# A change to a kernel

A Trainium2 kernel in Tile. Each change is traced through the code before it is run; then its result is given, and at the end why.

## The inputs

From the reference program:

~~~python
kernel_name = 'mk_gnn_ffn_d2_gnn_r8_2027c5'
~~~

The reference program's inputs, by name, type and shape:

~~~text
x: float32 [1250, 512]
src: int32 [41250]
dst: int32 [41250]
L0_gnn_wc: float32 [512, 512]
L0_gnn_wn: float32 [512, 512]
L0_gnn_bias: float32 [512]
L0_ffn_ln_g: float32 [512]
L0_ffn_ln_b: float32 [512]
L0_ffn_Wq: float32 [512, 512]
L0_ffn_Wk: float32 [512, 512]
L0_ffn_Wv: float32 [512, 512]
L0_ffn_Wo: float32 [512, 512]
L0_ffn_qn_g: float32 [64]
L0_ffn_kn_g: float32 [64]
L0_ffn_gate_W: float32 [512, 8]
L0_ffn_gate_b: float32 [8]
L0_ffn_W1: float32 [8, 512, 256]
L0_ffn_b1: float32 [8, 256]
L0_ffn_W2: float32 [8, 256, 512]
L0_ffn_b2: float32 [8, 512]
L1_gnn_W_self: float32 [512, 512]
L1_gnn_W_neigh: float32 [512, 512]
L1_gnn_bias: float32 [512]
L1_gnn_gamma: float32 [512]
L1_gnn_beta: float32 [512]
L1_ffn_pos_w: float32 [512, 1, 3]
L1_ffn_pos_b: float32 [512]
L1_ffn_qkv_w: float32 [1536, 512]
L1_ffn_qkv_b: float32 [1536]
L1_ffn_wo_w: float32 [512, 512]
L1_ffn_wo_b: float32 [512]
~~~

## The kernel

This version passes the check below.

~~~python
from contextlib import ExitStack
import concourse.bass as bass
import concourse.tile as tile
from concourse import bass_isa, mybir
from concourse._compat import with_exitstack
from concourse.bass import ds
from concourse.masks import make_identity
F32 = mybir.dt.float32
F16 = mybir.dt.float16
U16 = mybir.dt.uint16
I32 = mybir.dt.int32
AF = mybir.ActivationFunctionType
ALU = mybir.AluOpType
AX = mybir.AxisListType
N = 1250
P = 125
T = N // P
D = 512
K = D // 128
H = 8
DH = D // H
E = 8
FF = 256
NE = 41250
NCK = NE // P
GC = 10
G = NCK // GC
TOPK = 16
CHUNKS = ((0, 4), (4, 8), (8, 10))
EPS = 1e-5
LOWEST = -3.0e38
@with_exitstack
def tile_gnn_ffn_d2(ctx: ExitStack, tc: tile.TileContext, a: dict, out: bass.AP):
    nc = tc.nc
    PSUM = bass.MemoryType.PSUM
    const = ctx.enter_context(tc.tile_pool(name="const", bufs=1))
    keep = ctx.enter_context(tc.tile_pool(name="keep", bufs=1))
    wpool = ctx.enter_context(tc.tile_pool(name="wpool", bufs=3))
    work = ctx.enter_context(tc.tile_pool(name="work", bufs=2))
    def span(t0, t1):
        return slice(t0 * P, t1 * P)
    def load_w(w, name):
        t = wpool.tile([128, K, D], F32, tag="w", name=name)
        nc.sync.dma_start(t, w.rearrange("(k p) f -> p k f", p=128))
        return t
    def load_expert(e):
        t = wpool.tile([128, 2 * K * FF], F32, tag="w", name=f"we{e}")
        w1 = t[:, : K * FF].rearrange("p (k f) -> p k f", k=K)
        w2 = t[:, K * FF :].rearrange("p (f d) -> p f d", f=FF // 128)
        nc.sync.dma_start(w1, a["W1"][e].rearrange("(k p) f -> p k f", p=128))
        nc.sync.dma_start(w2, a["W2"][e].rearrange("(f p) d -> p f d", p=128))
        return w1, w2
    def row(v, name, n=D):
        t = const.tile([P, n], F32, name=name)
        nc.scalar.dma_start(t, bass.AP(tensor=v.tensor, offset=v.offset, ap=[[0, P], [1, n]]))
        return t
    def cols(v, name):
        t = const.tile(list(v.shape), F32, name=name)
        nc.scalar.dma_start(t, v)
        return t
    X = keep.tile([P, T, D], F32, name="X")
    ATu = keep.tile([P, T, N], U16, name="ATu")
    atf_pool = tc.tile_pool(name="atf", bufs=1)
    atf = atf_pool.__enter__()
    AT = atf.tile([P, T, N], F32, name="AT")
    with (
        tc.tile_pool(name="edges", bufs=1) as ix,
        tc.tile_pool(name="onehot", bufs=4) as oh,
        tc.tile_pool(name="ps_adj", bufs=2, space=PSUM) as ps_adj,
    ):
        dst_gi = ix.tile([G, GC * P], I32, name="dst_gi")
        dst_i = ix.tile([P, NCK], I32, name="dst_i")
        src_i = ix.tile([P, NCK], I32, name="src_i")
        nc.sync.dma_start(dst_gi, a["dst_g"])
        nc.scalar.dma_start(dst_i, a["dst_c"])
        nc.scalar.dma_start(src_i, a["src_c"])
        for h in range(2):
            s = slice(h * T // 2, (h + 1) * T // 2)
            nc.sync.dma_start(X[:, s, :], a["x"].rearrange("(t p) d -> p t d", p=P)[:, s, :])
        w_c = load_w(a["wc"], "w_c")
        w_n = load_w(a["wn"], "w_n")
        w_q = load_w(a["Wq"], "w_q")
        bias0 = row(a["bias0"], "bias0")
        ln_g = cols(a["ln_g"], "ln_g")
        ln_b = cols(a["ln_b"], "ln_b")
        qn_g = cols(a["qn_g"], "qn_g")
        kn_g = cols(a["kn_g"], "kn_g")
        gate_w = cols(a["gate_W"], "gate_w")
        gate_b = row(a["gate_b"], "gate_b", E)
        b1 = cols(a["b1"], "b1")
        b2 = cols(a["b2"], "b2")
        bias1 = row(a["bias1"], "bias1")
        gamma = row(a["gamma"], "gamma")
        beta1 = row(a["beta"], "beta1")
        pos_w = cols(a["pos_w"], "pos_w")
        pos_b = cols(a["pos_b"], "pos_b")
        qk_b = cols(a["qk_b"], "qk_b")
        v_b = row(a["v_b"], "v_b")
        wo_b = row(a["wo_b"], "wo_b")
        ident = const.tile([128, 128], F32, name="ident")
        make_identity(nc, ident)
        ones = const.tile([P, 1], F32, name="ones")
        nc.vector.memset(ones, 1.0)
        causal = const.tile([P, P], F32, name="causal")
        nc.gpsimd.memset(causal, 0.0)
        nc.gpsimd.affine_select(
            out=causal, in_=causal, compare_op=ALU.is_ge, fill=LOWEST, base=0,
            pattern=[[-1, P]], channel_multiplier=1,
        )
        ids = ix.tile([P, N], F16, name="ids")
        nc.gpsimd.iota(ids, pattern=[[1, N]], base=0, channel_multiplier=0,
                       allow_small_or_imprecise_dtypes=True)
        low = ix.tile([G, T], F32, name="low")
        nc.gpsimd.iota(low, pattern=[[P, T]], base=0, channel_multiplier=0,
                       allow_small_or_imprecise_dtypes=True)
        g_end = ix.tile([G, 1], F32, name="g_end")
        nc.gpsimd.iota(g_end, pattern=[[0, 1]], base=GC, channel_multiplier=GC,
                       allow_small_or_imprecise_dtypes=True)
        dst_gf = ix.tile([G, GC * P], F32, name="dst_gf")
        nc.vector.tensor_copy(dst_gf, dst_gi)
        d_min = ix.tile([G, 1], F32, name="d_min")
        d_max = ix.tile([G, 1], F32, name="d_max")
        nc.vector.tensor_reduce(d_min, dst_gf, AX.X, ALU.min)
        nc.vector.tensor_reduce(d_max, dst_gf, AX.X, ALU.max)
        dst_f = ix.tile([P, NCK], F32, name="dst_f")
        src_f = ix.tile([P, NCK], F32, name="src_f")
        nc.vector.tensor_copy(dst_f, dst_i)
        nc.vector.tensor_copy(src_f, src_i)
        live = ix.tile([G, T], F32, name="live")
        below = ix.tile([G, T], F32, name="below")
        nc.vector.tensor_scalar(live, low, d_max, None, op0=ALU.is_le)
        nc.vector.tensor_scalar(below, low, float(P), d_min, op0=ALU.add, op1=ALU.is_gt)
        nc.vector.tensor_mul(live, live, below)
        g_rest = ix.tile([G, 1], F32, name="g_rest")
        nc.vector.tensor_scalar(g_rest, g_end, -1.0, float(NCK + GC), op0=ALU.mult, op1=ALU.add)
        marks = ix.tile([G, 2, T], F32, name="marks")
        nc.vector.tensor_scalar(marks[:, 0, :], live, g_rest, None, op0=ALU.mult)
        nc.vector.tensor_scalar(marks[:, 1, :], live, g_end, None, op0=ALU.mult)
        tops = ix.tile([G, 2, T], F32, name="tops")
        nc.gpsimd.partition_all_reduce(tops, marks, G, bass_isa.ReduceOp.max)
        first = ix.tile([1, T], F32, name="first")
        nc.vector.tensor_scalar(first, tops[0:1, 0, :], -1.0, float(NCK), op0=ALU.mult, op1=ALU.add)
        limits = ix.tile([1, 2, T], I32, name="limits")
        nc.vector.tensor_tensor(limits[:, 0, :], first, tops[0:1, 1, :], ALU.min)
        nc.vector.tensor_copy(limits[:, 1, :], tops[0:1, 1, :])
        zero = ix.tile([P, 4 * P], F16, name="zero")
        nc.vector.memset(zero, 0.0)
        for m in range(T):
            begin = nc.values_load(limits[0:1, 0, m : m + 1], min_val=0, max_val=NCK - GC)
            end = nc.values_load(limits[0:1, 1, m : m + 1], min_val=0, max_val=NCK)
            acc = [ps_adj.tile([P, 512], F32, name=f"acc{j}") for j in range(3)]
            for j, (t0, t1) in enumerate(CHUNKS):
                n = (t1 - t0) * P
                nc.tensor.matmul(acc[j][:, :n], zero[:, :P], zero[:, :n], start=True, stop=False)
            with tc.For_i(begin, end, GC) as c_any:
                c0 = nc.s_assert_within(c_any, 0, NCK - GC)
                for c in range(GC):
                    d_hot = oh.tile([P, P], F16, name="d_hot")
                    s_hot = oh.tile([P, N], F16, name="s_hot")
                    nc.vector.tensor_scalar(d_hot, ids[:, span(m, m + 1)], dst_f[:, ds(c0 + c, 1)],
                                            None, op0=ALU.is_equal)
                    nc.vector.tensor_scalar(s_hot, ids, src_f[:, ds(c0 + c, 1)],
                                            None, op0=ALU.is_equal)
                    for j, (t0, t1) in enumerate(CHUNKS):
                        nc.tensor.matmul(acc[j][:, : (t1 - t0) * P], d_hot, s_hot[:, span(t0, t1)],
                                         start=False, stop=False)
            for j, (t0, t1) in enumerate(CHUNKS):
                n = (t1 - t0) * P
                nc.tensor.matmul(acc[j][:, :n], zero[:, :P], zero[:, :n], start=False, stop=True)
                nc.scalar.copy(AT[:, m, span(t0, t1)], acc[j][:, :n])
            nc.gpsimd.tensor_copy(ATu[:, m, :], AT[:, m, :])
    psum = ctx.enter_context(tc.tile_pool(name="psum", bufs=3, space=PSUM))
    def ps_mm():
        return psum.tile([128, 512], F32, tag="mm", name="ps_mm")
    def ps_tp():
        return psum.tile([128, 512], F32, tag="tp", name="ps_tp", bufs=2)
    def ps_o():
        return psum.tile([128, 512], F32, tag="o", name="ps_o", bufs=2)
    def ps_sm():
        return psum.tile([128, 512], F32, tag="sm", name="ps_sm", bufs=1)
    def norm(dest, x):
        st = work.tile([P, 6], F32, name="st")
        mv = work.tile([P, 2], F32, name="mv")
        rs = work.tile([P, 1], F32, name="rs")
        nc.vector.bn_stats(st, x)
        nc.vector.bn_aggr(mv, st)
        nc.vector.tensor_scalar(rs, mv[:, 1:2], EPS, None, op0=ALU.add)
        nc.vector.reciprocal(rs, rs)
        nc.scalar.sqrt(rs, rs)
        nc.vector.tensor_scalar(dest, x, mv[:, 0:1], rs, op0=ALU.subtract, op1=ALU.mult)
    def transposed(x):
        ps = ps_tp()
        for k in range(K):
            nc.tensor.transpose(ps[:, k * P : (k + 1) * P], x[:, k * 128 : (k + 1) * 128], ident[:P, :P])
        return ps[:, : K * P].rearrange("p (k n) -> p k n", k=K)
    def product(ps, xT, t, w):
        for k in range(K):
            nc.tensor.matmul(ps, xT[:, k, span(t, t + 1)], w[:, k, :], start=(k == 0), stop=(k == K - 1))
    with tc.tile_pool(name="g0", bufs=1) as g0:
        hT = g0.tile([128, K, N], F32, name="hT")
        nb = g0.tile([P, T, D], F32, name="nb")
        for t in range(T):
            h = work.tile([P, D], F32, name="h")
            norm(h, X[:, t, :])
            nc.gpsimd.tensor_add(X[:, t, :], X[:, t, :], bias0)
            nc.scalar.copy(hT[:, :, span(t, t + 1)], transposed(h))
            ps = ps_mm()
            product(ps[:P], hT, t, w_n)
            nc.scalar.copy(nb[:, t, :], ps[:P])
        for t in range(T):
            cnt = ps_sm()
            for d in range(T):
                nc.tensor.matmul(cnt[:P, :1], AT[:, d, span(t, t + 1)], ones, start=(d == 0), stop=(d == T - 1))
            rc = work.tile([P, 1], F32, name="rc")
            nc.vector.reciprocal(rc, cnt[:P, :1])
            own = ps_mm()
            product(own[:P], hT, t, w_c)
            agg = ps_o()
            for d in range(T):
                nc.tensor.matmul(agg[:P], AT[:, d, span(t, t + 1)], nb[:, d, :], start=(d == 0), stop=(d == T - 1))
            u = work.tile([P, D], F32, name="u")
            nc.vector.tensor_add(u, X[:, t, :], own[:P])
            nc.vector.scalar_tensor_tensor(X[:, t, :], agg[:P], rc, u, op0=ALU.mult, op1=ALU.add)
    atf_pool.__exit__(None, None, None)
    def attention_out(o, sums, t):
        r = work.tile([P, H], F32, name="r")
        nc.vector.reciprocal(r, sums)
        o_sb = work.tile([P, H, DH], F32, tag="heads", name="o_sb")
        nc.vector.tensor_mul(o_sb, o[:P].rearrange("p (h d) -> p h d", h=H),
                             r[:, :, None].to_broadcast([P, H, DH]))
        oT = work.tile([128, K, P], F32, tag="xT4", name="oT")
        nc.scalar.copy(oT, transposed(o_sb.rearrange("p h d -> p (h d)")))
        return oT
    def weighted_values(o, h, probs, V, n_tiles, ap):
        pT = ap.tile([P, T, P], F32, name="pT")
        for t0 in range(0, n_tiles, 4):
            t1 = min(t0 + 4, n_tiles)
            ps = ps_tp()
            for t in range(t0, t1):
                nc.tensor.transpose(ps[:P, span(t - t0, t - t0 + 1)], probs[:, span(t, t + 1)], ident[:P, :P])
            nc.scalar.copy(pT[:, t0:t1, :], ps[:P, : (t1 - t0) * P].rearrange("p (t n) -> p t n", n=P))
        for t in range(n_tiles):
            nc.tensor.matmul(o[:P, h * DH : (h + 1) * DH], pT[:, t, :], V[:, t, h * DH : (h + 1) * DH],
                             start=(t == 0), stop=(t == n_tiles - 1))
    def attend(scores, values, finish):
        steps = [(i, h) for i in range(T) for h in range(H)]
        made = {steps[0]: scores(*steps[0])}
        for n, (i, h) in enumerate(steps):
            if n + 1 < len(steps):
                made[steps[n + 1]] = scores(*steps[n + 1])
            values(i, h, made.pop((i, h)))
            if h == H - 1:
                finish(i)
    w_k = load_w(a["Wk"], "w_k")
    w_v = load_w(a["Wv"], "w_v")
    y_pool = tc.tile_pool(name="y0", bufs=1)
    y0 = y_pool.__enter__()
    yT = y0.tile([128, K, N], F32, name="yT")
    with tc.tile_pool(name="qkv0", bufs=1) as qkv0:
        qT = qkv0.tile([128, K, N], F32, name="qT")
        kT = qkv0.tile([128, K, N], F32, name="kT")
        V = qkv0.tile([P, T, D], F32, name="V")
        for t in range(T):
            h = work.tile([P, D], F32, name="h")
            norm(h, X[:, t, :])
            h2 = work.tile([P, D], F32, name="u")
            norm(h2, h)
            hT = work.tile([128, K, P], F32, tag="xT4", name="hT_t")
            ps = transposed(h2)
            for k in range(K):
                nc.scalar.activation(hT[:, k, :], ps[:, k, :], AF.Identity,
                                     bias=ln_b[:, k : k + 1], scale=ln_g[:, k : k + 1])
            for w, g, dest in ((w_q, qn_g, qT), (w_k, kn_g, kT)):
                ps = ps_mm()
                product(ps[:P], hT, 0, w)
                sq = work.tile([P, D], F32, name="sq")
                nc.scalar.square(sq, ps[:P])
                ss = work.tile([P, H], F32, name="ss")
                nc.vector.tensor_reduce(ss, sq.rearrange("p (h d) -> p h d", h=H), AX.X, ALU.add)
                nc.vector.tensor_scalar(ss, ss, 1e-12, None, op0=ALU.add)
                nc.vector.reciprocal(ss, ss)
                nc.scalar.sqrt(ss, ss)
                xn = work.tile([P, H, DH], F32, tag="heads", name="xn")
                nc.vector.tensor_mul(xn, ps[:P].rearrange("p (h d) -> p h d", h=H),
                                     ss[:, :, None].to_broadcast([P, H, DH]))
                nc.vector.tensor_scalar(dest[:, :, span(t, t + 1)], transposed(xn.rearrange("p h d -> p (h d)")),
                                        g, 1.0 if dest is qT else float(DH) ** 0.5, op0=ALU.mult, op1=ALU.mult)
            ps = ps_mm()
            product(ps[:P], hT, 0, w_v)
            nc.scalar.copy(V[:, t, :], ps[:P])
        w_o = load_w(a["Wo"], "w_o")
        experts = {0: load_expert(0), 1: load_expert(1)}
        with tc.tile_pool(name="att0", bufs=2) as at0:
            row_state = {}
            def scores0(i, h):
                if h == 0:
                    sums = work.tile([P, H], F32, name="sums")
                    row_state[i] = (ps_o(), sums)
                sums = row_state[i][1]
                j, b = h // 2, h % 2 * DH
                n = (i + 1) * P
                s = at0.tile([P, N], F32, name="s")
                for t0 in range(0, i + 1, 4):
                    t1 = min(t0 + 4, i + 1)
                    ps = ps_mm()
                    nc.tensor.matmul(ps[:P, : (t1 - t0) * P], qT[b : b + DH, j, span(i, i + 1)],
                                     kT[b : b + DH, j, span(t0, t1)], start=True, stop=True)
                    if t1 == i + 1:
                        if t1 - 1 > t0:
                            nc.scalar.copy(s[:, span(t0, i)], ps[:P, : (i - t0) * P])
                        nc.vector.tensor_add(s[:, span(i, i + 1)], ps[:P, span(i - t0, i - t0 + 1)], causal)
                    else:
                        nc.scalar.copy(s[:, span(t0, t1)], ps[:P, : (t1 - t0) * P])
                nm = at0.tile([P, 1], F32, name="nm")
                nc.vector.tensor_reduce(nm, s[:, :n], AX.X, ALU.max, negate=True)
                nc.scalar.activation(s[:, :n], s[:, :n], AF.Exp, bias=nm, accum_out=sums[:, h : h + 1])
                return s
            def values0(i, h, probs):
                weighted_values(row_state[i][0], h, probs, V, i + 1, at0)
            def finish0(i):
                oT = attention_out(*row_state.pop(i), i)
                ps = ps_sm()
                for f in range(K):
                    for k in range(K):
                        nc.tensor.matmul(ps[:, f * P : (f + 1) * P], w_o[:, k, f * 128 : (f + 1) * 128],
                                         oT[:, k, :], start=(k == 0), stop=(k == K - 1))
                nc.vector.tensor_copy(yT[:, :, span(i, i + 1)], ps[:, : K * P].rearrange("p (k n) -> p k n", k=K))
            attend(scores0, values0, finish0)
    with tc.tile_pool(name="moe", bufs=2) as moe:
        gate = moe.tile([P, T, E], F32, name="gate", bufs=1)
        for t in range(T):
            ps = ps_sm()
            for k in range(K):
                nc.tensor.matmul(ps[:P, :E], yT[:, k, span(t, t + 1)], gate_w[:, k, :],
                                 start=(k == 0), stop=(k == K - 1))
            g = moe.tile([P, E], F32, name="g")
            nc.vector.tensor_add(g, ps[:P, :E], gate_b)
            nm = moe.tile([P, 1], F32, name="nm")
            nc.vector.tensor_reduce(nm, g, AX.X, ALU.max, negate=True)
            total = moe.tile([P, 1], F32, name="total")
            nc.scalar.activation(g, g, AF.Exp, bias=nm, accum_out=total)
            nc.vector.reciprocal(total, total)
            nc.vector.tensor_scalar(gate[:, t, :], g, total, None, op0=ALU.mult)
            ps = ps_tp()
            nc.tensor.transpose(ps[:E, :P], gate[:, t, :], ident[:P, :P])
            gT = moe.tile([E, P], F32, name="gT")
            nc.vector.tensor_copy(gT, ps[:E, :P])
            ps = ps_o()
            nc.tensor.matmul(ps[:P], gT, b2, start=True, stop=True)
            nc.vector.tensor_add(X[:, t, :], X[:, t, :], ps[:P])
        for e in range(E):
            if e + 2 < E:
                experts[e + 2] = load_expert(e + 2)
            elif e + 2 == E:
                w_s = load_w(a["W_self"], "w_s")
            else:
                w_m = load_w(a["W_neigh"], "w_m")
            w1, w2 = experts.pop(e)
            hid = moe.tile([128, FF // 128, N], F32, name="hid")
            for f in range(FF // 128):
                for t0, t1 in CHUNKS:
                    n = (t1 - t0) * P
                    ps = ps_mm()
                    for k in range(K):
                        nc.tensor.matmul(ps[:, :n], w1[:, k, f * 128 : (f + 1) * 128], yT[:, k, span(t0, t1)],
                                         start=(k == 0), stop=(k == K - 1))
                    c = e * (FF // 128) + f
                    nc.scalar.activation(hid[:, f, span(t0, t1)], ps[:, :n], AF.Gelu_apprx_tanh,
                                         bias=b1[:, c : c + 1])
            for t in range(T):
                ps = ps_o()
                for f in range(FF // 128):
                    nc.tensor.matmul(ps[:P], hid[:, f, span(t, t + 1)], w2[:, f, :],
                                     start=(f == 0), stop=(f == FF // 128 - 1))
                nc.vector.scalar_tensor_tensor(X[:, t, :], ps[:P], gate[:, t, e : e + 1], X[:, t, :],
                                               op0=ALU.mult, op1=ALU.add)
    y_pool.__exit__(None, None, None)
    with tc.tile_pool(name="g1", bufs=1) as g1, tc.tile_pool(name="adj", bufs=2) as adj:
        w_q = load_w(a["qkv"][:, :D], "w_q1")
        hT = g1.tile([128, K, N], F32, name="hT1")
        nb = g1.tile([P, T, D], F32, name="nb1")
        for t in range(T):
            h = work.tile([P, D], F32, name="h")
            norm(h, X[:, t, :])
            nc.scalar.copy(hT[:, :, span(t, t + 1)], transposed(h))
            ps = ps_mm()
            product(ps[:P], hT, t, w_m)
            nc.scalar.copy(nb[:, t, :], ps[:P])
        for t in range(T):
            at = adj.tile([P, N], F32, name="at")
            nc.gpsimd.tensor_copy(at, ATu[:, t, :])
            deg = work.tile([P, 1], F32, name="rc")
            nc.vector.tensor_reduce(deg, at, AX.X, ALU.add)
            nc.vector.tensor_scalar(deg, deg, 1.0, None, op0=ALU.max)
            nc.vector.reciprocal(deg, deg)
            ad = adj.tile([P, T, P], F32, name="ad")
            for t0, t1 in CHUNKS:
                ps = ps_tp()
                for s in range(t0, t1):
                    nc.tensor.transpose(ps[:P, span(s - t0, s - t0 + 1)], at[:, span(s, s + 1)], ident[:P, :P])
                nc.scalar.copy(ad[:, t0:t1, :], ps[:P, : (t1 - t0) * P].rearrange("p (t n) -> p t n", n=P))
            own = ps_mm()
            product(own[:P], hT, t, w_s)
            agg = ps_o()
            for s in range(T):
                nc.tensor.matmul(agg[:P], ad[:, s, :], nb[:, s, :], start=(s == 0), stop=(s == T - 1))
            u = work.tile([P, D], F32, name="u")
            nc.vector.tensor_add(u, own[:P], bias1)
            nc.vector.scalar_tensor_tensor(u, agg[:P], deg, u, op0=ALU.mult, op1=ALU.add)
            h = work.tile([P, D], F32, name="h")
            norm(h, u)
            nc.gpsimd.tensor_mul(h, h, gamma)
            nc.gpsimd.tensor_add(h, h, beta1)
            nc.gpsimd.tensor_add(X[:, t, :], X[:, t, :], h)
    w_k = load_w(a["qkv"][:, D : 2 * D], "w_k1")
    w_v = load_w(a["qkv"][:, 2 * D :], "w_v1")
    with tc.tile_pool(name="qkv1", bufs=1) as qkv1:
        qT = qkv1.tile([128, K, N], F32, name="qT1")
        kT = qkv1.tile([128, K, N], F32, name="kT1")
        V = qkv1.tile([P, T, D], F32, name="V1")
        with tc.tile_pool(name="conv", bufs=1) as conv:
            hT = conv.tile([128, K, N + 2], F32, name="hTp")
            xT = conv.tile([128, K, N], F32, name="xT")
            nc.vector.memset(hT[:, :, 0:1], 0.0)
            nc.vector.memset(hT[:, :, N + 1 : N + 2], 0.0)
            for t in range(T):
                h = work.tile([P, D], F32, name="h")
                norm(h, X[:, t, :])
                nc.gpsimd.tensor_add(X[:, t, :], X[:, t, :], wo_b)
                nc.scalar.copy(hT[:, :, 1 + t * P : 1 + (t + 1) * P], transposed(h))
            for k in range(K):
                c = xT[:, k, :]
                nc.vector.tensor_scalar(c, hT[:, k, 1 : N + 1], pos_w[:, k, 1:2], pos_b[:, k : k + 1],
                                        op0=ALU.mult, op1=ALU.add)
                nc.vector.scalar_tensor_tensor(c, hT[:, k, 0:N], pos_w[:, k, 0:1], c, op0=ALU.mult, op1=ALU.add)
                nc.vector.scalar_tensor_tensor(c, hT[:, k, 2 : N + 2], pos_w[:, k, 2:3], c,
                                               op0=ALU.mult, op1=ALU.add)
                nc.gpsimd.tensor_add(c, c, hT[:, k, 1 : N + 1])
            for w, dest, c0, by in ((w_q, qT, 0, float(D) ** -0.5), (w_k, kT, K, 1.0)):
                for f in range(K):
                    for t0, t1 in CHUNKS:
                        n = (t1 - t0) * P
                        ps = ps_mm()
                        for k in range(K):
                            nc.tensor.matmul(ps[:, :n], w[:, k, f * 128 : (f + 1) * 128], xT[:, k, span(t0, t1)],
                                             start=(k == 0), stop=(k == K - 1))
                        nc.vector.tensor_scalar(dest[:, f, span(t0, t1)], ps[:, :n], qk_b[:, c0 + f : c0 + f + 1],
                                                by, op0=ALU.add, op1=ALU.mult)
            w_o = load_w(a["wo"], "w_o1")
            for t in range(T):
                ps = ps_mm()
                product(ps[:P], xT, t, w_v)
                nc.vector.tensor_add(V[:, t, :], ps[:P], v_b)
        with tc.tile_pool(name="att1", bufs=2) as at1:
            row_state = {}
            def scores1(i, h):
                if h == 0:
                    sums = work.tile([P, H], F32, name="sums")
                    row_state[i] = (ps_o(), sums)
                sums = row_state[i][1]
                j, b = h // 2, h % 2 * DH
                s = at1.tile([P, N], F32, name="s1")
                for t0, t1 in CHUNKS:
                    ps = ps_mm()
                    nc.tensor.matmul(ps[:P, : (t1 - t0) * P], qT[b : b + DH, j, span(i, i + 1)],
                                     kT[b : b + DH, j, span(t0, t1)], start=True, stop=True)
                    nc.scalar.copy(s[:, span(t0, t1)], ps[:P, : (t1 - t0) * P])
                best = at1.tile([P, TOPK], F32, name="best")
                rest = at1.tile([P, N], F32, name="rest")
                nc.vector.max(out=best[:, 0:8], in_=s)
                nc.vector.match_replace(out=rest, in_to_replace=best[:, 0:8], in_values=s, imm_value=LOWEST)
                nc.vector.max(out=best[:, 8:16], in_=rest)
                nc.vector.match_replace(out=rest, in_to_replace=best[:, 8:16], in_values=rest, imm_value=LOWEST)
                nm = at1.tile([P, 1], F32, name="nm1")
                nc.vector.tensor_scalar(nm, best[:, 0:1], -1.0, None, op0=ALU.mult)
                nc.scalar.activation(s, s, AF.Exp, bias=nm)
                nc.vector.scalar_tensor_tensor(s, rest, LOWEST, s, op0=ALU.is_equal, op1=ALU.mult,
                                               accum_out=sums[:, h : h + 1])
                return s
            def values1(i, h, probs):
                weighted_values(row_state[i][0], h, probs, V, T, at1)
            def finish1(i):
                oT = attention_out(*row_state.pop(i), i)
                ps = ps_sm()
                for k in range(K):
                    nc.tensor.matmul(ps[:P], oT[:, k, :], w_o[:, k, :], start=(k == 0), stop=(k == K - 1))
                nc.vector.tensor_add(X[:, i, :], X[:, i, :], ps[:P])
                nc.sync.dma_start(out[span(i, i + 1), :], X[:, i, :])
            attend(scores1, values1, finish1)
def kernel(**inputs):
    import numpy as np
    import concourse.bacc as bacc
    from concourse.bass_utils import run_bass_kernel_spmd
    v = {k: np.asarray(x) for k, x in inputs.items()}
    def columns(x):
        return x.reshape(-1, 128).T
    src, dst = v["src"], v["dst"]
    arrays = {
        "x": v["x"],
        "src_c": src.reshape(NCK, P).T,
        "dst_c": dst.reshape(NCK, P).T,
        "dst_g": dst.reshape(G, GC * P),
        "wc": v["L0_gnn_wc"],
        "wn": v["L0_gnn_wn"],
        "bias0": v["L0_gnn_bias"],
        "ln_g": columns(v["L0_ffn_ln_g"]),
        "ln_b": columns(v["L0_ffn_ln_b"]),
        "Wq": v["L0_ffn_Wq"],
        "Wk": v["L0_ffn_Wk"],
        "Wv": v["L0_ffn_Wv"],
        "Wo": v["L0_ffn_Wo"],
        "qn_g": np.tile(v["L0_ffn_qn_g"], 2).reshape(128, 1),
        "kn_g": np.tile(v["L0_ffn_kn_g"], 2).reshape(128, 1),
        "gate_W": v["L0_ffn_gate_W"].reshape(K, 128, E).transpose(1, 0, 2),
        "gate_b": v["L0_ffn_gate_b"],
        "W1": v["L0_ffn_W1"],
        "b1": columns(v["L0_ffn_b1"]),
        "W2": v["L0_ffn_W2"],
        "b2": v["L0_ffn_b2"],
        "W_self": v["L1_gnn_W_self"].T,
        "W_neigh": v["L1_gnn_W_neigh"].T,
        "bias1": v["L1_gnn_bias"],
        "gamma": v["L1_gnn_gamma"],
        "beta": v["L1_gnn_beta"],
        "pos_w": v["L1_ffn_pos_w"].reshape(K, 128, 3).transpose(1, 0, 2),
        "pos_b": columns(v["L1_ffn_pos_b"]),
        "qkv": v["L1_ffn_qkv_w"].T,
        "qk_b": columns(v["L1_ffn_qkv_b"][: 2 * D]),
        "v_b": v["L1_ffn_qkv_b"][2 * D :],
        "wo": v["L1_ffn_wo_w"].T,
        "wo_b": v["L1_ffn_wo_b"],
    }
    nc = bacc.Bacc("TRN2", target_bir_lowering=False, num_devices=1)
    feed, args = {}, {}
    for name, x in arrays.items():
        x = np.ascontiguousarray(x)
        feed[f"in_{name}"] = x
        args[name] = nc.dram_tensor(f"in_{name}", x.shape, mybir.dt.from_np(x.dtype), kind="ExternalInput").ap()
    out = nc.dram_tensor("out", (N, D), F32, kind="ExternalOutput").ap()
    with tile.TileContext(nc) as tc:
        tile_gnn_ffn_d2(tc, args, out)
    r = run_bass_kernel_spmd(nc, [feed], core_ids=[0])
    return r.results[0]["out"]
~~~

## The check

Each version is built for the chip and then run in the instruction-level simulator with its race detector on. The run must end, and the outputs must be finite and agree with the reference within bounds. A version can fail by a data race, a semaphore race, a deadlock, NaN or inf, wrong values, a read of memory that it has not written, or a refusal by the build. The simulator fills memory that was never written with NaN and refuses most reads of bytes that still belong to an earlier tile. Tile gives a tile its slot at its first write; tiles of one tag take their slots in the order in which the code first writes them, while other ready work may be reordered; a deadlock over slots is found when the kernel is built.

## Change 1, to the kernel above

~~~diff
--- before.py
+++ after.py
@@ -59,7 +59,9 @@
         nc.scalar.dma_start(t, v)
         return t
     X = keep.tile([P, T, D], F32, name="X")
-    ATu = keep.tile([P, T, N], U16, name="ATu")
+    atu_pool = tc.tile_pool(name="atu", bufs=1)
+    atu = atu_pool.__enter__()
+    ATu = atu.tile([P, T, N], U16, name="ATu")
     atf_pool = tc.tile_pool(name="atf", bufs=1)
     atf = atf_pool.__enter__()
     AT = atf.tile([P, T, N], F32, name="AT")
@@ -169,7 +171,8 @@
                 nc.tensor.matmul(acc[j][:, :n], zero[:, :P], zero[:, :n], start=False, stop=True)
                 nc.scalar.copy(AT[:, m, span(t0, t1)], acc[j][:, :n])
             nc.gpsimd.tensor_copy(ATu[:, m, :], AT[:, m, :])
-    psum = ctx.enter_context(tc.tile_pool(name="psum", bufs=3, space=PSUM))
+    psum_pool = tc.tile_pool(name="psum", bufs=3, space=PSUM)
+    psum = psum_pool.__enter__()
     def ps_mm():
         return psum.tile([128, 512], F32, tag="mm", name="ps_mm")
     def ps_tp():
@@ -412,6 +415,7 @@
             nc.gpsimd.tensor_mul(h, h, gamma)
             nc.gpsimd.tensor_add(h, h, beta1)
             nc.gpsimd.tensor_add(X[:, t, :], X[:, t, :], h)
+    atu_pool.__exit__(None, None, None)
     w_k = load_w(a["qkv"][:, D : 2 * D], "w_k1")
     w_v = load_w(a["qkv"][:, 2 * D :], "w_v1")
     with tc.tile_pool(name="qkv1", bufs=1) as qkv1:
@@ -451,42 +455,109 @@
                 ps = ps_mm()
                 product(ps[:P], xT, t, w_v)
                 nc.vector.tensor_add(V[:, t, :], ps[:P], v_b)
-        with tc.tile_pool(name="att1", bufs=2) as at1:
-            row_state = {}
-            def scores1(i, h):
-                if h == 0:
-                    sums = work.tile([P, H], F32, name="sums")
-                    row_state[i] = (ps_o(), sums)
-                sums = row_state[i][1]
-                j, b = h // 2, h % 2 * DH
-                s = at1.tile([P, N], F32, name="s1")
-                for t0, t1 in CHUNKS:
-                    ps = ps_mm()
-                    nc.tensor.matmul(ps[:P, : (t1 - t0) * P], qT[b : b + DH, j, span(i, i + 1)],
-                                     kT[b : b + DH, j, span(t0, t1)], start=True, stop=True)
-                    nc.scalar.copy(s[:, span(t0, t1)], ps[:P, : (t1 - t0) * P])
-                best = at1.tile([P, TOPK], F32, name="best")
-                rest = at1.tile([P, N], F32, name="rest")
-                nc.vector.max(out=best[:, 0:8], in_=s)
-                nc.vector.match_replace(out=rest, in_to_replace=best[:, 0:8], in_values=s, imm_value=LOWEST)
-                nc.vector.max(out=best[:, 8:16], in_=rest)
-                nc.vector.match_replace(out=rest, in_to_replace=best[:, 8:16], in_values=rest, imm_value=LOWEST)
-                nm = at1.tile([P, 1], F32, name="nm1")
-                nc.vector.tensor_scalar(nm, best[:, 0:1], -1.0, None, op0=ALU.mult)
-                nc.scalar.activation(s, s, AF.Exp, bias=nm)
-                nc.vector.scalar_tensor_tensor(s, rest, LOWEST, s, op0=ALU.is_equal, op1=ALU.mult,
-                                               accum_out=sums[:, h : h + 1])
-                return s
-            def values1(i, h, probs):
-                weighted_values(row_state[i][0], h, probs, V, T, at1)
+        psum_pool.__exit__(None, None, None)
+        TAIL = N - 1024
+        parts = ((0, 0, 0), (1, TAIL, 1536), (0, 512, 512), (1, TAIL + 512, 2048))
+        with (
+            tc.tile_pool(name="att1", bufs=2) as at1,
+            tc.tile_pool(name="ps_s1", bufs=1, space=PSUM) as ps_s1,
+            tc.tile_pool(name="ps_t1", bufs=2, space=PSUM) as ps_t1,
+            tc.tile_pool(name="ps_o1", bufs=1, space=PSUM) as ps_o1,
+        ):
+            sel = at1.tile([H, D], F32, name="sel", bufs=1)
+            nc.gpsimd.memset(sel, 1.0)
+            for base, step, mult in ((0, 1, -DH), (DH - 1, -1, DH)):
+                nc.gpsimd.affine_select(out=sel, in_=sel, compare_op=ALU.is_ge, fill=0.0, base=base,
+                                        pattern=[[step, D]], channel_multiplier=mult)
+            kz = wpool.tile([128, H, TAIL], F32, tag="w", name="kz")
+            nc.vector.memset(kz, 0.0)
+            nc.vector.tensor_copy(kz[:DH, 0::2, :], kT[:DH, :, 1024:N])
+            nc.scalar.copy(kz[DH:, 1::2, :], kT[DH:, :, 0:TAIL])
+            def tp1():
+                return ps_t1.tile([128, 512], F32, tag="t", name="ps_t1")
+            def scores1(i, j):
+                S = ps_s1.tile([P, 5 * 512], F32, name="S")
+                for a_, k0, c in parts:
+                    b = a_ * DH
+                    nc.tensor.matmul(S[:, c : c + 512], qT[b : b + DH, j, span(i, i + 1)],
+                                     kT[b : b + DH, j, k0 : k0 + 512], start=True, stop=True)
+                mid = S[:, 1024 : 1024 + 2 * (512 - TAIL)].rearrange("p (g x) -> p g x", g=2)[:, :, :TAIL]
+                nc.tensor.matmul(mid, qT[:, j, span(i, i + 1)], kz[:, 2 * j : 2 * j + 2, :], start=True, stop=True)
+                if j == 0:
+                    best = at1.tile([P, H, TOPK], F32, name="best")
+                    row_state[i] = [best, None]
+                best = row_state[i][0]
+                made = []
+                for a_ in range(2):
+                    s = S[:, a_ * 1310 : a_ * 1310 + N]
+                    top = best[:, 2 * j + a_, :]
+                    rest = at1.tile([P, N], F32, tag=f"rest{a_}", name="rest")
+                    nc.vector.max(out=top[:, 0:8], in_=s)
+                    nm = at1.tile([P, 1], F32, tag=f"nm{a_}", name="nm1")
+                    nc.gpsimd.tensor_scalar(nm, top[:, 0:1], -1.0, None, op0=ALU.mult)
+                    nc.vector.match_replace(out=rest, in_to_replace=top[:, 0:8], in_values=s, imm_value=LOWEST)
+                    e = at1.tile([P, N], F32, tag=f"e{a_}", name="e")
+                    nc.scalar.activation(e, s, AF.Exp, bias=nm)
+                    made.append((top, rest, nm, e))
+                for top, rest, nm, e in made:
+                    nc.vector.max(out=top[:, 8:16], in_=rest)
+                    nc.vector.match_replace(out=rest, in_to_replace=top[:, 8:16], in_values=rest, imm_value=LOWEST)
+                    nc.scalar.activation(rest, rest, AF.Exp, bias=nm)
+                    nc.gpsimd.tensor_sub(e, e, rest)
+                return [m[3] for m in made]
+            def values1(i, j, probs):
+                if j == 0:
+                    row_state[i][1] = ps_o1.tile([128, 512], F32, name="O")
+                O = row_state[i][1]
+                pT = [at1.tile([P, T, P], F32, tag=f"pT{a_}", name="pT1") for a_ in range(2)]
+                for a_ in range(2):
+                    for t0, t1 in CHUNKS:
+                        ps = tp1()
+                        for t in range(t0, t1):
+                            nc.tensor.transpose(ps[:P, span(t - t0, t - t0 + 1)], probs[a_][:, span(t, t + 1)],
+                                                ident[:P, :P])
+                        nc.scalar.copy(pT[a_][:, t0:t1, :],
+                                       ps[:P, : (t1 - t0) * P].rearrange("p (t n) -> p t n", n=P))
+                for t in range(T):
+                    for a_ in range(2):
+                        h = 2 * j + a_
+                        nc.tensor.matmul(O[a_ * DH : (a_ + 1) * DH, j * P : (j + 1) * P],
+                                         V[:, t, h * DH : (h + 1) * DH], pT[a_][:, t, :],
+                                         start=(t == 0), stop=(t == T - 1))
             def finish1(i):
-                oT = attention_out(*row_state.pop(i), i)
-                ps = ps_sm()
+                best, O = row_state.pop(i)
+                d = at1.tile([P, H, TOPK], F32, name="d_best")
+                nc.gpsimd.tensor_sub(d, best, best[:, :, 0:1].to_broadcast([P, H, TOPK]))
+                nc.scalar.activation(d, d, AF.Exp)
+                r = at1.tile([P, H], F32, name="r1")
+                nc.vector.tensor_reduce(r, d, AX.X, ALU.add)
+                nc.vector.reciprocal(r, r)
+                ps = tp1()
+                nc.tensor.transpose(ps[:H, :P], r, ident[:P, :P])
+                rT = at1.tile([H, P], F32, name="rT")
+                nc.scalar.copy(rT, ps[:H, :P])
+                ps = tp1()
+                for k in range(K):
+                    nc.tensor.matmul(ps[:, k * P : (k + 1) * P], sel[:, k * 128 : (k + 1) * 128], rT,
+                                     start=True, stop=True)
+                R = at1.tile([128, K * P], F32, name="R", bufs=1)
+                nc.scalar.copy(R, ps[:, : K * P])
+                oT = at1.tile([128, K, P], F32, name="oT1", bufs=1)
+                nc.vector.tensor_mul(oT.rearrange("p k n -> p (k n)"), O[:, : K * P], R)
+                ps = tp1()
                 for k in range(K):
                     nc.tensor.matmul(ps[:P], oT[:, k, :], w_o[:, k, :], start=(k == 0), stop=(k == K - 1))
                 nc.vector.tensor_add(X[:, i, :], X[:, i, :], ps[:P])
                 nc.sync.dma_start(out[span(i, i + 1), :], X[:, i, :])
-            attend(scores1, values1, finish1)
+            row_state = {}
+            steps = [(i, j) for i in range(T) for j in range(H // 2)]
+            made = {steps[0]: scores1(*steps[0])}
+            for n, (i, j) in enumerate(steps):
+                if n + 1 < len(steps):
+                    made[steps[n + 1]] = scores1(*steps[n + 1])
+                values1(i, j, made.pop((i, j)))
+                if j == H // 2 - 1:
+                    finish1(i)
 def kernel(**inputs):
     import numpy as np
     import concourse.bacc as bacc
~~~

### Trace

1. Hunks in order.
- Hunk 1: `ATu` ([125, 10, 1250] U16) moves from `keep` to its own pool `atu`.
- Hunk 2: the `psum` pool is entered by hand.
- Hunk 3: `atu` closes after the `g1` block.
- Hunk 4: `psum` closes, and layer-1 attention runs per head pair `j`. New PSUM tiles are `S` (5 banks), `ps_t1` (2) and `O` (1). New SBUF tiles are `sel`, `kz` (tag "w"), `best`, `rest0/1`, `e0/1`, `nm0/1`, `pT0/1`, `d_best`, `r1`, `rT`, `R`, `oT1`.

2. Pool lifetimes. The last read of `ATu` is `nc.gpsimd.tensor_copy(at, ATu[:, t, :])` in `g1`, before the exit. `atf`, `y0`, `g1` and `adj`, opened after `atu`, are all closed by then. After `psum_pool.__exit__`, hunk 4 calls none of `ps_mm`, `ps_sm`, `transposed` or `attention_out`, only `tp1()`. PSUM holds 5 + 2 + 1 = 8 banks, exactly full.

3. SBUF bytes per partition during `att1`, each tile rounded up to 32.
- `const`: six rows 12288, `b2` 2048, `ident` and `causal` 1024, `gate_w` 128, `b1` and `pos_w` 128, eight small tiles 256; total 15872.
- `X` 20480; `wpool` 3 × 8192 = 24576 (`kz` needs 8·226·4 = 7232).
- `work`: 2 × (4·2048 + 2016 + 7·32) = 20864.
- `qkv1`: 20000 + 20000 + 20480 = 60480.
- `att1`: six tags × 2 × 5024 = 60288, `sel` 2048, `best` 1024, `d_best` 1024, `nm` 128, `r1` 64, `rT` 1024, `R` 2016, `oT1` 2016; total 69632.

The sum is 211904. The Trainium skill, "SBUF — State Buffer", gives 224 KiB active less 16 KiB scratch, which is 212992. It fits by about 1,000 bytes, and only because the 25024 bytes of `ATu` are free.

4. Does the layout of `S` give both heads all keys in order? `TAIL` = 226. Head 0 gets keys 0..511 at columns 0..511 (bank 0) and keys 512..1023 at 512..1023 (bank 1). Head 1 gets keys 226..737 at 1536..2047 (bank 3) and keys 738..1249 at 2048..2559 (bank 4). `mid` spans 1024..1595 with x = 286, cut to `:TAIL`: columns 1024..1249 and 1310..1535, both in bank 2, 452 columns in all. So `S[:, 0:1250]` ends with keys 1024..1249, and `S[:, 1310:2560]` begins with keys 0..225. The unwritten gap 1250..1309 lies in neither slice.

5. `kz`. The memset writes all of it. Even entries, rows 0..63, take `kT[:DH, :, 1024:N]`; odd entries, rows 64..127, take `kT[DH:, :, 0:TAIL]`. Both copies are [64, 4, 226] and stay on their partitions. With all 128 rows of `qT[:, j, ...]`, the zero half cancels the other head. For j = 3, entries 6 and 7 give the tail of head 6 and the front of head 7. For its slot, `w_o1` and `kz` follow `w_q1`, `w_k1`, `w_v1`, whose readers all end in `conv`, so two of the three slots are needed.

6. Can row tiles collide in a bank of `S`? The matmuls at row 0 write banks 0 and 1, those at row 64 write banks 3 and 4, and the 128-row matmul alone writes bank 2. Each is `start=True, stop=True`. VectorE (`max`, `match_replace`) and ScalarE (`activation(e, s, ...)`) read the same banks, and both heads read bank 2. Tile serializes same-bank pairs of two engines within one tensor, and `S` is one tensor.

7. Operands. GpSimd touches `sel`, `nm`, `top`, `e`, `rest`, `d` and `best`, all in SBUF. `tensor_mul(oT..., O[:, : K * P], R)` and the last `tensor_add` each have one PSUM input. The head-1 slice starts at byte 5240, a multiple of 4.

8. Softmax values. After the two `match_replace` rounds, `rest` holds `LOWEST` at the 16 chosen keys and `s` elsewhere. `Exp` of −3e38 − max has a finite argument and gives 0. Elsewhere `e` and `rest` are the same function of the same fp32 input and bias, so `tensor_sub(e, e, rest)` gives exactly 0. `finish1` sums exp(best − best[0]) over 16 values; the first term is 1, so the reciprocal is finite. All eight heads of `best` are written by j = 0..3, before `finish1(i)`.

9. Do the two interleaved groups in `O` clear each other's bits? a_ = 0 writes partitions 0..63 (quadrants 0, 1), and a_ = 1 writes 64..127 (quadrants 2, 3). The Trainium skill, "PSUM — Partial Sum Buffer", says a starting matmul clears the bits of the bank only on the quadrants it writes, so groups in different quadrants are independent. At t = 0 each starts; t = 1..9 add. At j = 1 the start clears bits over columns 0..124, whose group has finished, and the data stays. j = 3 ends at column 499. The column tiles write disjoint partitions, which that page allows within one bank.

10. Normalisation and layout. `sel[h, d]` keeps 1 where d − 64h ≥ 0 and 63 − d + 64h ≥ 0. Block k of `sel` against `rT` gives `R[p, k·125 + n]` = r[n, 2k + p // 64], the head stored in `O[p, k·125 + n]`. Row p of `oT[:, k, :]` is feature 128k + p, matching `w_o[:, k, :]`. The four `sel` matmuls all start at row 0 and use disjoint columns without accumulating. The copy reads only the 500 written columns.

11. Slots, in code order scores(0), scores(1), values(0), scores(2), and so on to step 39.
- `S` (1 slot): scores(n+1) needs the readers of S(n). These need `e` and `rest` of step n−2, freed by values(n−2) and the subtraction, both written earlier.
- `e` (2 slots): steps n and n+1 are live.
- `best` (2 slots): scores1(i+1, 0) precedes `finish1(i)`, so two are live; best(i+2) comes after `finish1(i)`.
- `O`, `R`, `oT1` (1 slot each): the next first write follows `finish1(i)`, which holds their last reads.
- `tp1` (2 slots): each tile is read straight after it is written.

No request waits on later code.

12. Weighing. No fault was followed to a failure. The tightest point is space, with about 1,000 bytes to spare, so a refusal by the build is the likeliest alternative. The riskiest new access is the interleaved accumulation in `O`, closed by `O[a_ * DH : (a_ + 1) * DH, ...]`, which puts the groups in separate quadrants. The version should pass.

Verdict before the run: it passes the check (chance of passing: 70 in 100).

### Result

The version passed the check.

## Why change 1 passed

A near version failed with a data race:

~~~text
PsumBankConflict: PSUM bank conflict (core 0): PE WRITE(S_7210) and the earlier PE WRITE(S_7210) both use PSUM bank 2, partitions 0-31, and nothing orders them: the earlier instruction is PE instruction #5333 and engine PE is only synchronized with PE instructions through #5332. PSUM collision: two Tensor Engine matmuls from different row tiles (stationary operands at SBUF partitions 0 and 64, tiling mode 64x128) write the same PSUM bank quadrant (partitions 0-124 and 0-124) without ordering. The PE array runs different row tiles of one tiling mode concurrently; on trn2 this is NRT error 1004 (PSUM_COLLISION) at 4 or more fp32 columns per matmul and silently wrong sums at 1-2 columns.
[cut]
~~~

From that version to this one:

~~~diff
--- before.py
+++ after.py
@@ -457,6 +457,6 @@
                 nc.vector.tensor_add(V[:, t, :], ps[:P], v_b)
         psum_pool.__exit__(None, None, None)
-        parts = ((0, 1024, 1250, 1024), (1, 226, 738, 1536), (0, 0, 512, 0),
-                 (1, 738, 1250, 2048), (0, 512, 1024, 512), (1, 0, 226, 1310))
+        TAIL = N - 1024
+        parts = ((0, 0, 0), (1, TAIL, 1536), (0, 512, 512), (1, TAIL + 512, 2048))
         with (
             tc.tile_pool(name="att1", bufs=2) as at1,
@@ -470,12 +470,18 @@
                 nc.gpsimd.affine_select(out=sel, in_=sel, compare_op=ALU.is_ge, fill=0.0, base=base,
                                         pattern=[[step, D]], channel_multiplier=mult)
+            kz = wpool.tile([128, H, TAIL], F32, tag="w", name="kz")
+            nc.vector.memset(kz, 0.0)
+            nc.vector.tensor_copy(kz[:DH, 0::2, :], kT[:DH, :, 1024:N])
+            nc.scalar.copy(kz[DH:, 1::2, :], kT[DH:, :, 0:TAIL])
             def tp1():
                 return ps_t1.tile([128, 512], F32, tag="t", name="ps_t1")
             def scores1(i, j):
                 S = ps_s1.tile([P, 5 * 512], F32, name="S")
-                for a_, k0, k1, c in parts:
+                for a_, k0, c in parts:
                     b = a_ * DH
-                    nc.tensor.matmul(S[:, c : c + k1 - k0], qT[b : b + DH, j, span(i, i + 1)],
-                                     kT[b : b + DH, j, k0:k1], start=True, stop=True)
+                    nc.tensor.matmul(S[:, c : c + 512], qT[b : b + DH, j, span(i, i + 1)],
+                                     kT[b : b + DH, j, k0 : k0 + 512], start=True, stop=True)
+                mid = S[:, 1024 : 1024 + 2 * (512 - TAIL)].rearrange("p (g x) -> p g x", g=2)[:, :, :TAIL]
+                nc.tensor.matmul(mid, qT[:, j, span(i, i + 1)], kz[:, 2 * j : 2 * j + 2, :], start=True, stop=True)
                 if j == 0:
                     best = at1.tile([P, H, TOPK], F32, name="best")
~~~

The tightest place is bank 2 of `S` (columns 1024..1535), which must hold head 0's keys 1024..1249 and head 1's keys 0..225. The near version wrote them with two matmuls, the entries `(0, 1024, 1250, 1024)` and `(1, 0, 226, 1310)`. With `b = a_ * DH` their stationary operands `qT[b : b + DH, j, ...]` start at partitions 0 and 64, and both write partitions 0..124 of that bank. This matches the message's pair: two PE writes of `S_7210` in bank 2, row tiles 0 and 64, unordered. The rule is in the message and in the Trainium skill, "PSUM — Partial Sum Buffer": different row tiles must not write one bank at the same time, and software has to keep them apart.

The passing version keeps four half-height matmuls, row 0 in banks 0 and 1, row 64 in banks 3 and 4. Bank 2 has one writer, `nc.tensor.matmul(mid, qT[:, j, span(i, i + 1)], kz[:, 2 * j : 2 * j + 2, :], start=True, stop=True)`, over all 128 rows. The zero half of each `kz` entry, left by `nc.vector.memset(kz, 0.0)`, cancels the other head. The pass comes from the simulator; a chip run is not run.

The trace in hindsight. Step 6 decided it: row 0 in banks 0 and 1, row 64 in banks 3 and 4, the 128-row matmul alone in bank 2; steps 4 and 5 supplied the column map and the zero halves of `kz`. Step 3 rested on a guessed padding of 32 bytes per tile; its sum recounts to 211904 under that guess, and the build settles only that the tiles fit. The run also settles, for the simulator, the interleaved groups in `O` (step 9), the slot order (step 11) and the subtraction `e - rest` within the check's bounds (step 8).

To carry over. When two heads' half-height matmuls (stationary operands at partitions 0 and 64) write one multi-bank PSUM tile, map every output column range to its bank and check that no bank and quadrant receives writes from both row tiles with nothing ordering them, even at disjoint columns.
